# A change to a kernel

A Trainium2 kernel in raw Bass. Each change is traced through the code before it is run; then its result is given, and at the end why.

## The inputs

The reference program's inputs, by name, type and shape:

~~~text
L0_attn_a_x: float32 [4, 512, 128]
L0_attn_a_W1: float32 [128, 256]
L0_attn_a_b1: float32 [256]
L0_attn_a_W2: float32 [128, 256]
L0_attn_a_b2: float32 [256]
L0_attn_a_conv_w: float32 [256, 4]
L0_attn_a_conv_b: float32 [256]
L0_attn_a_A_log: float32 [256, 16]
L0_attn_a_x_proj_w: float32 [256, 96]
L0_attn_a_dt_proj_w: float32 [64, 256]
L0_attn_a_dt_proj_b: float32 [256]
L0_attn_a_D_skip: float32 [256]
L0_attn_a_Wo: float32 [256, 128]
L0_attn_a_bo: float32 [128]
L0_attn_b_Wqkv: float32 [384, 128]
L0_attn_b_bqkv: float32 [384]
L0_attn_b_Wd: float32 [128, 128]
L0_attn_b_bd: float32 [128]
L0_ffn_ln1_g: float32 [128]
L0_ffn_ln1_b: float32 [128]
L0_ffn_ln2_g: float32 [128]
L0_ffn_ln2_b: float32 [128]
L0_ffn_wq: float32 [128, 128]
L0_ffn_bq: float32 [128]
L0_ffn_wk: float32 [128, 128]
L0_ffn_bk: float32 [128]
L0_ffn_wv: float32 [128, 128]
L0_ffn_bv: float32 [128]
L0_ffn_wo: float32 [128, 128]
L0_ffn_bo: float32 [128]
L0_ffn_gate_w: float32 [128, 8]
L0_ffn_gate_b: float32 [8]
L0_ffn_w1: float32 [8, 128, 512]
L0_ffn_b1: float32 [8, 512]
L0_ffn_w2: float32 [8, 512, 128]
L0_ffn_b2: float32 [8, 128]
~~~

## The kernel

This version passes the check below. Parts that the changes do not touch are left out, as marked.

~~~python
from contextlib import ExitStack, contextmanager
import numpy as np
import concourse.bass as bass
import concourse.mybir as mybir
F32 = mybir.dt.float32
BF16 = mybir.dt.bfloat16
ALU = mybir.AluOpType
ACT = mybir.ActivationFunctionType
AX = mybir.AxisListType
P = 128
B, S, H = 4, 512, 128
T = B * S
# ... lines 13 to 15 left out
MLP, N_STATE, DT_RANK, CONV_K = 256, 16, 64, 4
HALVES = MLP // P
NH, HD = 16, 8
# ... lines 19 to 32 left out
def lay_out(inputs):
# ... lines 34 to 56 left out
    rows = {"m_bo": a("bo"), "f_bv": f("bv"), "f_bo": f("bo"), "gate_b": f("gate_b"),
# ... lines 58 to 82 left out
def vec(core, name, k=0, n=1):
# ... lines 84 to 88 left out
def load_phase(core, nc):
    loaded = core.sem("x_and_weights_loaded")
    with nc.Block() as block:
        @block.sync
        def _(sp):
            n = 0
            x_tiles = core.dram["in_L0_attn_a_x"].rearrange("b (n p) h -> p (b n) h", p=P)
            for dst, src in [(core.x[:, :, :], x_tiles)] + [(core.w[k], core.dram[k]) for k in core.w]:
                sp.dma_start(dst, src).then_inc(loaded, 16)
                n += 16
            sp.wait_ge(loaded, n)
# ... lines 100 to 102 left out
def mamba_phase(core, nc):
    sem, x_sb = core.sem, core.x
    with ExitStack() as ctx:
        def sb(name, shape, dt=F32):
            return ctx.enter_context(nc.sbuf_tensor("m_" + name, shape, dt))
        ps = ctx.enter_context(nc.psum_tensor("m_ps", [P, 8, 512], F32))
        XT, U_IN, G_IN, XP, DT = 0, 1, 3, 5, 6
# ... lines 110 to 124 left out
        part = sb("part", [32, S], BF16)
        rest = sb("rest", [32, 2, S])
# ... lines 127 to 143 left out
        s = {n: sem("m_" + n) for n in names.split()}
        W1, W2, Wx, Wdt, Wo = (core.w[n] for n in ("m_W1", "m_W2", "m_xp", "m_dt", "m_Wo"))
        FREE = {"b_sb": 1, "decay": 2, "drive": 2, "hC_out": 1, "y_ps": 2, "x_out": 1}
        with nc.Block() as block:
            @block.gpsimd
            def _(pool):
# ... lines 150 to 153 left out
                pool.sem_inc(s["drive_out"], FREE["drive"])
                with pool.Fori(0, B) as b:
                    now = bass.ds(b * S, S)
                    pool.wait_ge(s["du_out"], b + 1)
                    for n in range(N_STATE):
# ... lines 159 to 161 left out
                        pool.sem_inc(s["passed"], 1)
# ... lines 163 to 166 left out
            def _(act):
# ... lines 168 to 170 left out
                with act.Fori(0, B) as b:
# ... lines 172 to 182 left out
                    act.sem_inc(s["passed"], 1)
# ... lines 184 to 190 left out
                act.sem_inc(s["b_sb"], FREE["b_sb"])
                with act.Fori(0, B) as b:
                    now = bass.ds(b * S, S)
                    act.wait_ge(s["delta_out"], b + 1)
                    for n in range(N_STATE):
# ... lines 196 to 200 left out
                        act.sem_inc(s["passed"], 1)
# ... lines 202 to 206 left out
            def _(dve):
# ... lines 208 to 210 left out
                with dve.Fori(0, B) as b:
# ... lines 212 to 215 left out
                    dve.sem_inc(s["passed"], 1)
# ... lines 217 to 238 left out
                with dve.Fori(0, B) as b:
# ... lines 240 to 242 left out
                    src = ps[DT_RANK:DT_RANK + 2 * N_STATE, XP, :]
                    nc.vector.tensor_copy(part[:, :], src).then_inc(s["split"], 1)
                    dve.wait_ge(s["split"], 6 * b + 1)
                    nc.vector.tensor_copy(bc[0:32, now], part[:, :])
                    nc.vector.tensor_tensor(rest[:, 0, :], src, part[:, :], ALU.subtract).then_inc(s["split"], 1)
                    dve.wait_ge(s["split"], 6 * b + 2)
                    nc.vector.tensor_copy(part[:, :], rest[:, 0, :]).then_inc(s["split"], 1)
                    dve.wait_ge(s["split"], 6 * b + 3)
                    nc.vector.tensor_copy(bc[32:64, now], part[:, :]).then_inc(s["split"], 1)
                    nc.vector.tensor_tensor(rest[:, 1, :], rest[:, 0, :], part[:, :],
                                            ALU.subtract).then_inc(s["split"], 1)
                    dve.wait_ge(s["split"], 6 * b + 5)
                    nc.vector.tensor_copy(bc[64:96, now], rest[:, 1, :]).then_inc(s["split"], 1)
# ... lines 256 to 287 left out
                dve.sem_inc(s["scan_out"], FREE["decay"])
                dve.sem_inc(s["hC_out"], FREE["hC_out"])
                dve.sem_inc(s["x_out"], FREE["x_out"])
# ... lines 291 to 325 left out
            def _(pe):
# ... lines 327 to 338 left out
                with pe.Fori(0, B) as b:
# ... lines 340 to 350 left out
                    pe.wait_ge(s["split"], 6 * b + 6)
                    pe.wait_ge(s["z_out"], b + 1)
                pe.sem_inc(s["y_ps"], FREE["y_ps"])
                with pe.Fori(0, B) as b:
                    now = bass.ds(b * S, S)
                    def spread(bank, r):
                        return nc.tensor.matmul(ps[:, bank, :], core.pick[:, r:r + 1].to_broadcast([96, P]),
# ... lines 358 to 382 left out
def layer_norm_stats(nc, dve, pool_rstd, src, tiles, buf, s, pre, i):
    for t in range(tiles):
        last = nc.vector.bn_stats(buf["stats"][:, t, :], src(t))
    last.then_inc(s[pre + "_stats"], 1)
    dve.wait_ge(s[pre + "_stats"], i)
    dve.sem_inc(s["passed"], 1)
    for t in range(tiles):
        last = nc.vector.bn_aggr(buf["mv"][:, t, :], buf["stats"][:, t, :])
# ... lines 391 to 394 left out
    for t in range(tiles):
        last = nc.vector.tensor_scalar(buf["out"][:, t, :], src(t), buf["mv"][:, t, 0:1], buf["rstd"][:, t:t + 1],
                                       ALU.subtract, ALU.mult)
# ... lines 398 to 402 left out
LN_NAMES = ("stats", "mv", "var", "rstd", "done")
PARTS = 3
QK_ROWS = PARTS * PARTS * HD
SHIFT_ROWS = QK_ROWS + PARTS
# ... lines 407 to 412 stand in the diff
        def sb(name, shape, dt=F32):
            return ctx.enter_context(nc.sbuf_tensor(tag + name, shape, dt))
        ps = ctx.enter_context(nc.psum_tensor(tag + "ps", [P, 8, 512], F32))
        UP, MAXQ, SCORE, O_BANK, MISC, MOE2 = (0, 1), (2, 3), (0, 2), 4, 5, (6, 7)
# ... lines 417 to 420 left out
                     "out": sb(n + "out", [P, TPB, H])}
        hnT = sb("hnT", [P, S])
# ... lines 423 to 430 stand in the diff
        max_rest = sb("max_rest", [NH * TPB, 2, P])
        e_sb = sb("e", [P, 2, GROUP, S])
        o_raw = sb("o_raw", [P, S])
        z_inv = sb("z_inv", [P, TPB, GROUP])
        o_nat = sb("o_nat", [P, TPB, NH, HD])
# ... lines 436 to 442 left out
        onehotT = sb("onehotT", [E, S])
        mid = sb("mid", [P, 2, FT, S])
# ... lines 445 to 451 stand in the diff
        s = {n: core.sem(tag + n) for n in names.split()}
        s.update({n + m: core.sem(tag + n + m) for n in ("ln_", "ln2_") for m in LN_NAMES})
        w = core.w
        q_scr, k_scr, m_scr = core.q_scr, core.k_scr, core.m_scr
# ... lines 456 to 460 left out
        WITH_EXPERT = [range(e * HEADS_Q // (LAST_WITH + 1), (e + 1) * HEADS_Q // (LAST_WITH + 1))
                       if e <= LAST_WITH else () for e in range(E)]
        with nc.Block() as block:
            @block.gpsimd
            def _(pool):
                def early(b):
                    layer_norm_rstd(nc, pool, core, ln["ln0"], s, "ln", 2 * b + 1)
                    layer_norm_rstd(nc, pool, core, ln["ln1"], s, "ln", 2 * b + 2)
                    pool.wait_ge(s["qk_sb"], 2 * b + 2)
                    for j in range(PARTS):
                        src = qk[:, :, :] if j == 0 else rest[:, :, j - 1, :]
                        pool.sem_inc(s["passed"], 1)
                        nc.gpsimd.tensor_copy(part[:, :, j, :], src).then_inc(s["split"], 1)
                        pool.wait_ge(s["split"], b * (2 * PARTS - 1) + 2 * j + 1)
                        if j < PARTS - 1:
# ... lines 476 to 481 stand in the diff
                    layer_norm_rstd(nc, pool, core, ln["ln2"], s, "ln2", b + 1)
                layer_norm_rstd(nc, pool, core, ln["ln2"], s, "ln2", B)
            @block.sync
            def _(sp):
# ... lines 486 to 512 stand in the diff
                    shifts(b)
            @block.scalar
            def _(act):
                act.sem_inc(s["e_out"], 2)
                act.sem_inc(s["o_raw_out"], 1)
                def biased(b):
                    act.wait_ge(s["qk_ps"], b + 1)
                    for i, n in enumerate(("bq", "bk")):
                        nc.scalar.activation(qk[:, i, :], ps[:, MOE2[i], :], ACT.Identity,
                                             bias=vec(core, n)).then_inc(s["qk_sb"], 1)
                def attention(b, ahead):
# ... lines 524 to 527 left out
                    for q in range(STEPS):
                        act.wait_ge(s["pv_ps"], b * STEPS + q + 1)
                        for pair in range(PAIRS):
                            i = q * PAIRS + pair
                            act.wait_ge(s["s_ps"], b * STEPS * PAIRS + i + 1 + 1)
                            nc.scalar.activation(e_sb[:, q % 2, 2 * pair:2 * pair + 2, :],
                                                 ps[:, SCORE[i % 2]:SCORE[i % 2] + 2, :], ACT.Exp,
# ... lines 535 to 556 left out
                    attention(b, True)
                    experts(b)
                attention(B - 1, False)
# ... lines 560 to 566 stand in the diff
                dve.sem_inc(s["max_out"], 2)
                dve.sem_inc(s["acc_out"], 2)
                def norms(b):
# ... lines 570 to 572 left out
                def normed(b):
                    dve.wait_ge(s["hT_ps"], b + 1)
                    nc.vector.tensor_scalar(hnT[:, :], ps[:, MISC, :], vec(core, "ln1_g"), vec(core, "ln1_b"),
                                            ALU.mult, ALU.add).then_inc(s["hT_sb"], 1)
                def values(b):
                    dve.wait_ge(s["v_ps"], b + 1)
                    nc.vector.tensor_tensor(v_op[:, :, :, 0:HD],
                                            ps[:, MISC, :].rearrange("p (t h d) -> p t h d", t=TPB, d=HD),
                                            row(core, "f_bv").rearrange("p (h d) -> p h d", d=HD).unsqueeze(1)
                                            .to_broadcast([P, TPB, NH, HD]), ALU.add).then_inc(s["v_sb"], 1)
# ... lines 583 to 587 left out
                def minus_maxima(b):
# ... lines 589 to 592 left out
                    nc.vector.scalar_tensor_tensor(out=max_rest[:, 0, :], in0=minus, scalar=-1.0, in1=max_part[:, 0, :],
                                                   op0=ALU.mult, op1=ALU.subtract).then_inc(s["m_split"], 1)
# ... lines 595 to 597 left out
                    nc.vector.tensor_tensor(max_rest[:, 1, :], max_rest[:, 0, :], max_part[:, 1, :],
                                            ALU.subtract).then_inc(s["m_split"], 1)
                    dve.wait_ge(s["m_split"], 5 * b + 4)
                    nc.vector.tensor_copy(max_part[:, 2, :], max_rest[:, 1, :]).then_inc(s["m_split"], 1)
                def attention(b, ahead):
                    dve.wait_ge(s["ln_done"], 2 * b + 2)
                    nc.vector.tensor_tensor(x2[:, :, :], ln["ln0"]["out"][:, :, :],
                                            row(core, "f_bo").unsqueeze(1).to_broadcast([P, TPB, H]),
# ... lines 606 to 609 left out
                    for g in range(GROUPS):
                        dve.wait_ge(s["oT_ps"], b * GROUPS + g + 2)
                        o_ps = ps[:, MISC, :].rearrange("p (t h c) -> p t h c", t=TPB, c=HEAD_COLS)
                        nc.vector.reciprocal(z_inv[:, :, :], o_ps[:, :, :, HD]).then_inc(s["z_out"], 1)
                        dve.wait_ge(s["z_out"], b * GROUPS + g + 1)
                        nc.vector.tensor_tensor(o_nat[:, :, g * GROUP:(g + 1) * GROUP, :], o_ps[:, :, :, 0:HD],
                                                z_inv[:, :, :].unsqueeze(3).to_broadcast([P, TPB, GROUP, HD]),
# ... lines 617 to 619 left out
                def router(b):
# ... lines 621 to 630 left out
                    nc.vector.tensor_tensor(lg[:, :, :], ps[:, MISC, 0:TPB * E].rearrange("p (t e) -> p t e", t=TPB),
                                            row(core, "gate_b").unsqueeze(1).to_broadcast([P, TPB, E]),
# ... lines 633 to 636 left out
                    nc.vector.tensor_tensor(lg[:, :, :], lg[:, :, :], top[:, :].unsqueeze(2).to_broadcast([P, TPB, E]),
                                            ALU.is_equal).then_inc(s["tie_out"], 1)
                    dve.wait_ge(s["tie_out"], b + 1)
                    down_count = w["countdown"].unsqueeze(1).to_broadcast([P, TPB, E])
# ... lines 641 to 644 left out
                    nc.vector.tensor_tensor(onehot[:, :, :], down_count,
                                            first[:, :].unsqueeze(2).to_broadcast([P, TPB, E]),
                                            ALU.is_equal).then_inc(s["hot_out"], 1)
                def experts(b, ahead):
# ... lines 649 to 665 left out
                    dve.wait_ge(s["acc_out"], (b + 1) * (E + 1) + 2)
                    tiles = bass.ds(b * TPB, TPB)
                    nc.vector.tensor_tensor(x_sb[:, tiles, :], x_sb[:, tiles, :], acc[:, :, :],
                                            ALU.add).then_inc(s["x_out"], 1)
                norms(0)
                normed(0)
                values(0)
                maxima(0, range(HEADS_Q))
                minus_maxima(0)
                with dve.Fori(0, B - 1) as b:
                    attention(b, True)
                    router(b)
                    experts(b, True)
                attention(B - 1, False)
                router(B - 1)
                experts(B - 1, False)
# ... lines 682 to 688 stand in the diff
                def turn(src, done):
                    for t in range(TPB):
                        last = nc.tensor.transpose(ps[:, MISC, t * P:(t + 1) * P], src(t), core.ident[:, :])
                    last.then_inc(done, 1)
                def turn_normed(b):
                    pe.wait_ge(s["ln_done"], 2 * b + 2)
                    turn(lambda t: ln["ln1"]["out"][:, t, :], s["hT_ps"])
                def project(b):
                    pe.wait_ge(s["hT_sb"], b + 1)
                    for i, n in enumerate(("f_wq", "f_wk")):
                        last = nc.tensor.matmul(ps[:, MOE2[i], :], w[n], hnT[:, :], start=True, stop=True)
                    last.then_inc(s["qk_ps"], 1)
                def project_values(b):
                    for t in range(TPB):
                        last = nc.tensor.matmul(ps[:, MISC, t * H:(t + 1) * H], hnT[:, t * P:(t + 1) * P], w["f_wv"],
                                                start=True, stop=True)
                    last.then_inc(s["v_ps"], 1)
# ... lines 706 to 713 stand in the diff
                def turn_maxima(b):
                    pe.wait_ge(s["v_sb"], b + 1)
                    pe.wait_ge(s["max_out"], (b + 1) * HEADS_Q + 2)
                    pe.sem_inc(s["passed"], 1)
                    nc.tensor.transpose(ps[0:HEADS_Q, MISC, 0:P], row_max[:, :, :].rearrange("p h t -> p (h t)"),
                                        core.ident[:, :]).then_inc(s["mT_ps"], 1)
                def attention(b, ahead):
                    pe.wait_ge(s["m_loaded"], 16 * (b + 1))
                    def scores(q):
                        g, t = q // TPB, q % TPB
                        for pair in range(PAIRS):
                            i = q * PAIRS + pair
# ... lines 726 to 733 stand in the diff
                        pe.wait_ge(s["e_out"], b * STEPS * PAIRS + (q + 1) * PAIRS + 2)
                        if t == 0:
# ... lines 736 to 776 left out
                def experts(b, ahead):
                    def up(e, f):
# ... lines 779 to 781 left out
                        nc.tensor.matmul(ps[:, UP[i % 2], :], w1[:, e, f * P:(f + 1) * P], h2T[:, :],
                                         start=True, stop=True).then_inc(s["up_ps"], 1)
                    def down(e, t):
# ... lines 785 to 788 left out
                        for f in range(FT):
                            last = nc.tensor.matmul(ps[:, MOE2[e % 2], t * H:(t + 1) * H],
                                                    mid[:, e % 2, f, t * P:(t + 1) * P], w2[:, e, f, :],
# ... lines 792 to 794 left out
                    pe.wait_ge(s["weights_in"], 32)
# ... lines 796 to 834 left out
def delta_phase(core, nc):
    x_sb = core.x
    with ExitStack() as ctx:
        def sb(name, shape, dt=F32):
            return ctx.enter_context(nc.sbuf_tensor("d_" + name, shape, dt))
        ps = ctx.enter_context(nc.psum_tensor("d_ps", [P, 8, 512], F32))
        SCORE, MISC, WIDE, Z_BANK, ZT_BANK = (0, 1, 2, 3), 5, (6, 7), (4, 6), (5, 7)
# ... lines 842 to 845 left out
        early = sb("early", [P, 9 * S])
        qk, swap, rest = (early[:, i * S:(i + 2) * S].rearrange("p (i s) -> p i s", i=2) for i in (0, 2, 7))
        part = early[:, 4 * S:7 * S].bitcast(BF16).rearrange("p (i j s) -> p i j s", i=2, j=PARTS)
        e_blk, m_blk, prod, xz_blk = (early[:, i * S:(i + 2) * S].rearrange("p (t i j) -> p t i j", t=TPB, i=BLK)
# ... lines 850 to 852 left out
        k_op = shared[0:96, 0:NH * S // 2].bitcast(BF16).rearrange("p (h s) -> p h s", h=NH)
        vn = sb("vn", [P, TPB, NH, HD])
        row_max = sb("row_max", [P, NH, TPB])
        max_part = sb("max_part", [NH * TPB, PARTS, P], BF16)
# ... lines 857 to 873 left out
        q_op = late[0:96, NH * S // 2:].bitcast(BF16).rearrange("p (h s) -> p h s", h=NH)
        names = ("passed set hT_ps hT_sb qk_ps qk_sb swapped rot1 rot2 rot3 split parts_stored q_loaded k_loaded v_ps v_sb "
# ... lines 876 to 878 left out
                 "o_ps bias_out x_out").split()
# ... lines 880 to 883 left out
        q_scr, k_scr, m_scr = core.q_scr, core.k_scr, core.m_scr
# ... lines 885 to 887 left out
        FREE_SCORES = len(SCORE)
        BLK_STEPS = 2 * (BLK - 1)
# ... lines 890 to 897 left out
            return ps[:, TURN[half], 0:GROUPS // 2 * P]
        with nc.Block() as block:
            @block.gpsimd
            def _(pool):
                nc.gpsimd.memset(xT[:, :, :, :], 0.0).then_inc(s["set"], 1)
                def early(b):
                    layer_norm_rstd(nc, pool, core, ln, s, "ln", b + 1)
                    pool.wait_ge(s["rot3"], b + 1)
                    for j in range(PARTS):
                        src = qk[:, :, :] if j == 0 else rest[:, :, :]
                        pool.sem_inc(s["passed"], 1)
                        nc.gpsimd.tensor_copy(part[:, :, j, :], src).then_inc(s["split"], 1)
                        pool.wait_ge(s["split"], b * (2 * PARTS - 1) + 2 * j + 1)
                        if j < PARTS - 1:
                            nc.gpsimd.tensor_tensor(rest[:, :, :], src, part[:, :, j, :],
                                                    ALU.subtract).then_inc(s["split"], 1)
                            pool.wait_ge(s["split"], b * (2 * PARTS - 1) + 2 * j + 2)
                def mask(b):
                    pool.wait_ge(s["e_stored"], 16 * BLKS * (b + 1))
                    pool.wait_ge(s["sums_out"], NH * (b + 1))
                    for hd in range(NH):
                        nc.gpsimd.tensor_tensor(e_nat[:, hd, :, :], e_nat[:, hd, :, :],
                                                w["off_blocks"].unsqueeze(1).to_broadcast([P, TPB, P]),
                                                ALU.mult).then_inc(s["masked"], 1)
                early(0)
                with pool.Fori(0, B - 1) as b:
                    mask(b)
                    pool.wait_ge(s["x_stored"], 16 * (b + 1))
                    early(b + 1)
                mask(B - 1)
            @block.sync
            def _(sp):
# ... lines 930 to 949 stand in the diff
                    sp.wait_ge(s["m_split"], 5 * (b + 1))
                    sp.dma_start(m_scr[b].rearrange("j r s -> r j s"), max_part[:, :, :]).then_inc(s["m_stored"], 16)
                    sp.wait_ge(s["m_stored"], 16 * (b + 1))
                    sp.dma_start(q_op[QK_ROWS:SHIFT_ROWS, :, :],
# ... lines 954 to 986 left out
            def _(act):
                act.sem_inc(s["e_out"], FREE_SCORES)
                def early(b):
                    act.wait_ge(s["hT_ps"], b + 1)
                    nc.scalar.copy(hT[:, :], ps[:, MISC, :]).then_inc(s["hT_sb"], 1)
                    act.wait_ge(s["qk_ps"], b + 1)
                    for i, n in enumerate(("dbq", "dbk")):
                        nc.scalar.activation(qk[:, i, :], ps[:, WIDE[i], :], ACT.Identity,
                                             bias=vec(core, n)).then_inc(s["qk_sb"], 1)
# ... lines 996 to 1041 left out
            def _(dve):
# ... lines 1043 to 1049 left out
                dve.sem_inc(s["max_out"], FREE_SCORES)
                swap_pairs = [i ^ 1 if i % HD < 2 else i for i in range(32)]
                def early(b):
                    layer_norm_stats(nc, dve, None, lambda t: x_sb[:, b * TPB + t, :], TPB, ln, s, "ln", b + 1)
                    dve.wait_ge(s["qk_sb"], 2 * b + 2)
                    dve.sem_inc(s["passed"], 1)
                    nc.vector.stream_shuffle(swap[:, :, :], qk[:, :, :], swap_pairs).then_inc(s["swapped"], 1)
                    dve.wait_ge(s["swapped"], b + 1)
                    nc.vector.tensor_tensor(qk[:, :, :], qk[:, :, :], w["cos"].unsqueeze(1).to_broadcast([P, 2, S]),
                                            ALU.mult).then_inc(s["rot1"], 1)
                    nc.vector.tensor_tensor(swap[:, :, :], swap[:, :, :], w["sin"].unsqueeze(1).to_broadcast([P, 2, S]),
                                            ALU.mult).then_inc(s["rot2"], 1)
                    dve.wait_ge(s["rot1"], b + 1)
                    dve.wait_ge(s["rot2"], b + 1)
                    nc.vector.tensor_tensor(qk[:, :, :], qk[:, :, :], swap[:, :, :], ALU.add).then_inc(s["rot3"], 1)
                    dve.wait_ge(s["rot3"], b + 1)
                    nc.vector.tensor_tensor(swap[:, 0, :], qk[:, 0, :], qk[:, 1, :], ALU.mult).then_inc(s["prod_out"], 1)
                def maxima(b):
                    dve.wait_ge(s["v_ps"], b + 1)
                    nc.vector.tensor_tensor(vn[:, :, :, :],
                                            ps[:, MISC, :].rearrange("p (t h d) -> p t h d", t=TPB, d=HD),
                                            row(core, "d_bv").rearrange("p (h d) -> p h d", d=HD).unsqueeze(1)
                                            .to_broadcast([P, TPB, NH, HD]), ALU.add).then_inc(s["v_sb"], 1)
# ... lines 1073 to 1075 left out
                    for i in range(HEADS_Q):
                        n = (i % TPB + 1) * P
                        dve.wait_ge(s["max_ps"], b * HEADS_Q + i + 1)
                        nc.vector.tensor_reduce(row_max[:, i // TPB, i % TPB:i % TPB + 1],
                                                ps[:, SCORE[i % FREE_SCORES], 0:n], AX.X, ALU.max).then_inc(s["max_out"], 1)
                    dve.wait_ge(s["max_out"], (b + 1) * HEADS_Q + FREE_SCORES)
                    dve.wait_ge(s["sii_sb"], b + 1)
                    nc.vector.tensor_tensor(sii[:, :, :], sii[:, :, :], row_max[:, :, :].rearrange("p h t -> p t h"),
                                            ALU.subtract).then_inc(s["diff_out"], 1)
# ... lines 1085 to 1088 left out
                    nc.vector.scalar_tensor_tensor(out=max_rest[:, 0, :], in0=minus, scalar=-1.0, in1=max_part[:, 0, :],
                                                   op0=ALU.mult, op1=ALU.subtract).then_inc(s["m_split"], 1)
# ... lines 1091 to 1093 left out
                    nc.vector.tensor_tensor(max_rest[:, 1, :], max_rest[:, 0, :], max_part[:, 1, :],
                                            ALU.subtract).then_inc(s["m_split"], 1)
                    dve.wait_ge(s["m_split"], 5 * b + 4)
                    nc.vector.tensor_copy(max_part[:, 2, :], max_rest[:, 1, :]).then_inc(s["m_split"], 1)
                def blocks(b):
                    dve.wait_ge(s["eii_out"], b + 1)
                    dve.wait_ge(s["v_sb"], b + 1)
# ... lines 1101 to 1116 left out
                    done = b * (BLK_STEPS + 2)
# ... lines 1118 to 1121 left out
                    nc.vector.tensor_tensor(m_blk[:, :, :, :], e_blk[:, :, :, :],
                                            zi_blk[:, :, :].unsqueeze(3).to_broadcast([P, TPB, BLK, BLK]),
                                            ALU.mult).then_inc(s["blk_step"], 1)
                    for i in range(1, BLK):
                        dve.wait_ge(s["blk_step"], done + 2 * i - 1)
                        nc.vector.tensor_tensor(prod[:, :, 0:i, 0:i], xT_blk[:, :, 0:i, 0:i],
                                                m_blk[:, :, i, 0:i].unsqueeze(2).to_broadcast([P, TPB, i, i]),
                                                ALU.mult).then_inc(s["blk_step"], 1)
                        dve.wait_ge(s["blk_step"], done + 2 * i)
                        nc.vector.tensor_reduce(xT_blk[:, :, 0:i, i], prod[:, :, 0:i, 0:i], AX.X,
                                                ALU.add).then_inc(s["blk_step"], 1)
                    dve.wait_ge(s["blk_step"], done + BLK_STEPS + 1)
                    nc.vector.tensor_tensor(xz_blk[:, :, :, :], xT_blk[:, :, :, :],
                                            zi_blk[:, :, :].unsqueeze(3).to_broadcast([P, TPB, BLK, BLK]),
                                            ALU.mult).then_inc(s["blk_step"], 1)
                def solve(b):
                    tiles = bass.ds(b * TPB, TPB)
                    dve.wait_ge(s["ln_done"], b + 1)
                    nc.vector.tensor_tensor(x_sb[:, tiles, :], x_sb[:, tiles, :],
                                            row(core, "d_bd").unsqueeze(1).to_broadcast([P, TPB, H]),
# ... lines 1142 to 1147 left out
                    for t in range(TPB):
# ... lines 1149 to 1151 left out
                        if t == 0:
                            dve.wait_ge(s["v_out"], b + 1)
                            nc.vector.tensor_copy(g_nat[:, :, 0:HD], vn[:, t, :, :]).then_inc(s["gn_sb"], 2)
                        else:
# ... lines 1156 to 1158 left out
                            for half in range(2):
                                dve.wait_ge(s["gn_ps"], earlier + half + 1)
                                nc.vector.tensor_tensor(
                                    g_nat[:, heads[half], 0:HD], vn[:, t, heads[half], :],
                                    turn_bank(half).rearrange("p (h c) -> p h c", c=HEAD_COLS)[:, :, 0:HD],
# ... lines 1164 to 1169 left out
                        dve.sem_inc(s["passed"], 1)
                        with dve.Fori(1, BLKS) as k:
                            for half in range(2):
                                dve.wait_ge(s["at_ps"], 2 * (first + k) + half + 1)
                                nc.vector.tensor_tensor(of_half(aT, half), step_bank(half), of_half(xg, half),
                                                        ALU.add).then_inc(s["at_sb"], 1)
                    add_output(TPB - 1)
                early(0)
                with dve.Fori(0, B - 1) as b:
                    maxima(b)
                    blocks(b)
                    early(b + 1)
                    solve(b)
                maxima(B - 1)
# ... lines 1184 to 1186 left out
            def _(pe):
                pe.wait_ge(s["set"], 4)
                def turn(src, done, n=TPB, bank=MISC):
                    for t in range(n):
                        last = nc.tensor.transpose(ps[:, bank, t * P:(t + 1) * P], src(t), core.ident[:, :])
                    last.then_inc(done, 1)
                def early(b):
                    pe.wait_ge(s["ln_done"], b + 1)
                    turn(lambda t: ln["out"][:, t, :], s["hT_ps"])
                    pe.wait_ge(s["hT_sb"], b + 1)
                    for i in range(2):
                        last = nc.tensor.matmul(ps[:, WIDE[i], :], w["d_wqkv"][:, i * H:(i + 1) * H], hT[:, :],
                                                start=True, stop=True)
                    last.then_inc(s["qk_ps"], 1)
                def maxima(b):
# ... lines 1202 to 1204 left out
                    last.then_inc(s["v_ps"], 1)
                    pe.wait_ge(s["prod_out"], b + 1)
                    pe.wait_ge(s["v_sb"], b + 1)
                    for t in range(TPB):
# ... lines 1209 to 1216 stand in the diff
                        bank = SCORE[i % FREE_SCORES]
                        pe.wait_ge(s["max_out"], b * HEADS_Q + i + 1)
                        nc.tensor.matmul(ps[:, bank, 0:n], q_op[0:QK_ROWS, hd, t * P:(t + 1) * P],
                                         k_op[0:QK_ROWS, hd, 0:n], start=True, stop=False)
# ... lines 1221 to 1223 left out
                    pe.sem_inc(s["passed"], 1)
                    nc.tensor.transpose(ps[0:HEADS_Q, MISC, 0:P], row_max[:, :, :].rearrange("p h t -> p (h t)"),
                                        core.ident[:, :]).then_inc(s["mT_ps"], 1)
                def scores(b):
                    pe.wait_ge(s["m_loaded"], 16 * (b + 1))
                    def of_head(hd):
                        q, k = q_op[0:SHIFT_ROWS, hd, :], k_op[0:SHIFT_ROWS, hd, :]
                        i = b * SCORES + 3 * hd
                        pe.wait_ge(s["e_out"], i + 1)
                        nc.tensor.matmul(ps[:, SCORE[3 * hd % FREE_SCORES], 0:3 * P], k[:, 0:P], q[:, P:S],
                                         start=True, stop=True).then_inc(s["s_ps"], 1)
                        pe.wait_ge(s["e_out"], i + 2)
                        bank = SCORE[(3 * hd + 1) % FREE_SCORES]
# ... lines 1237 to 1240 left out
                        bank = SCORE[(3 * hd + 2) % FREE_SCORES]
# ... lines 1242 to 1275 left out
                    pe.sem_inc(s["passed"], 1)
# ... lines 1277 to 1279 left out
                def solve(b):
# ... lines 1281 to 1292 left out
                    def side_by_side(half, lhs, rhs, done):
# ... lines 1294 to 1299 left out
                        last.then_inc(done, 1)
                    def turn_half(half, src, done):
                        for j, g in enumerate(groups_of(half)):
                            last = nc.tensor.transpose(ps[:, TURN[half], j * P:(j + 1) * P], src[:, g, :], core.ident[:, :])
                        last.then_inc(done, 1)
# ... lines 1305 to 1356 left out
                early(0)
                with pe.Fori(0, B - 1) as b:
                    maxima(b)
                    scores(b)
                    early(b + 1)
# ... lines 1362 to 1378 left out
    core.sem = allocate
    yield
    core.sem = nc.alloc_semaphore
    nc.clear_and_free_semaphores(handles)
    nc.all_engine_barrier()
def build(nc, arrays, layers=(0, 1, 2, 3)):
    core = Core()
    with ExitStack() as ctx:
        core.sem = nc.alloc_semaphore
        core.dram = {}
        for name, a in arrays.items():
            core.dram[name] = nc.dram_tensor(name, a.shape, mybir.dt.from_np(a.dtype), kind="ExternalInput").ap()
        core.out = nc.dram_tensor("out_0", [B, S, H], F32, kind="ExternalOutput").ap()
        def keep(name, shape, dt=F32):
            return ctx.enter_context(nc.sbuf_tensor(name, shape, dt))
        core.x = keep("x", [P, TILES, H])[:, :, :]
        core.minus_half = keep("minus_half", [P, TPB])[:, :]
        core.w = {}
        mamba_weights = ExitStack()
        later = ("in_L0_attn_a_x", "ones", "f_w1", "f_w2")
        for name, a in sorted(arrays.items(), key=lambda item: item[0].startswith("m_")):
            if name not in later:
                core.w[name] = (mamba_weights if name.startswith("m_") else ctx).enter_context(nc.sbuf_tensor("sb_" + name, list(a.shape), mybir.dt.from_np(a.dtype)))[
# ... lines 1402 to 1408 stand in the diff
        core.z_scr = nc.dram_tensor("z_scr", [B, BLKS, NH, TPB, BLK], F32, kind="Internal").ap()
        load_phase(core, nc)
# ... lines 1411 to 1432 left out
~~~

## The check

Each version is built for the chip and then run in the instruction-level simulator with its race detector on. The run must end, and the outputs must be finite and agree with the reference within bounds. A version can fail by a data race, a semaphore race, a deadlock, NaN or inf, wrong values, a read of memory that it has not written, or a refusal by the build. The simulator fills memory that was never written with NaN and refuses most reads of bytes that still belong to an earlier tile. The race detector takes semaphore waits and drains, with what follows from them, as order. Queue order serves between TensorE's matmuls and transposes, except in the row-tile case below; on another engine it does not order a compute instruction's write after an earlier compute instruction's read, whatever the distance. It also counts as data races, when nothing orders them, two engines on one PSUM bank and 32-partition quadrant, reads included; two matmuls from different row tiles of one tiling mode into one bank and quadrant; and two Pool instructions in which different Q7 cores both read or both write the same 16 partitions, the cores being counted from each operand's start partition. A wait on an engine's compute instruction covers its earlier compute instructions. Most reads of SBUF or PSUM bytes last written under another tensor's name are refused, padding included.

## Change 1, to the kernel above

~~~diff
--- before.py
+++ after.py
@@ -407,6 +407,14 @@
 HEAD_COLS = 32
 GROUP = P // HEAD_COLS
 GROUPS = NH // GROUP
+def load_operand(sp, operand, parts, which, loaded):
+    for i in range(PARTS):
+        rows = operand[i * PARTS * HD:(i + 1) * PARTS * HD, :, :]
+        if which == 0:
+            source = parts[i:i + 1].to_broadcast([PARTS, HD, NH, S]).rearrange("j d h s -> j d (h s)")
+        else:
+            source = parts.rearrange("j d h s -> (j d) h s")
+        sp.dma_start(rows, source).then_inc(loaded, 16)
 def ffn_phase(core, nc, tag):
     x_sb = core.x
     with ExitStack() as ctx:
@@ -423,8 +431,8 @@
         qk = sb("qk", [P, 2, S])
         part = sb("part", [P, 2, PARTS, S], BF16)
         rest = sb("rest", [P, 2, 2, S])
-        q_op = sb("q_op", [96, NH, S], BF16)
-        k_op = sb("k_op", [96, NH, S], BF16)
+        q_op = sb("q_op", [P, NH, S], BF16)
+        k_op = sb("k_op", [P, NH, S], BF16)
         v_op = sb("v_op", [P, TPB, NH, HEAD_COLS])
         row_max = sb("row_max", [P, NH, TPB])
         max_part = sb("max_part", [NH * TPB, PARTS, P], BF16)
@@ -445,7 +453,7 @@
         acc = sb("acc", [P, TPB, H])
         w1 = sb("w1", [P, E, F])
         w2 = sb("w2", [P, E, FT, H])
-        names = ("passed weights_in ones_set v_zeroed hT_ps hT_sb qk_ps qk_sb split v_ps v_sb parts_stored q_loaded k_loaded "
+        names = ("passed weights_in rows_zeroed ones_in v_zeroed hT_ps hT_sb qk_ps qk_sb split v_ps v_sb parts_stored q_loaded k_loaded "
                  "max_ps max_out mT_ps m_split m_stored m_loaded s_ps e_out pv_ps o_raw_out oT_ps z_out o_out "
                  "on_ps on_sb wo_ps x2_step x2_out h2_ps h2_sb lg_ps lg_out top_out tie_out rank_out pick_out hot_out "
                  "hotT_ps hotT_sb b2_ps acc_out up_ps mid_out down_ps x_out")
@@ -476,6 +484,8 @@
                             nc.gpsimd.tensor_tensor(rest[:, :, j, :], src, part[:, :, j, :],
                                                     ALU.subtract).then_inc(s["split"], 1)
                             pool.wait_ge(s["split"], b * (2 * PARTS - 1) + 2 * j + 2)
+                nc.gpsimd.memset(q_op[QK_ROWS // 32 * 32:, :, :], 0.0).then_inc(s["rows_zeroed"], 1)
+                nc.gpsimd.memset(k_op[QK_ROWS // 32 * 32:, :, :], 0.0).then_inc(s["rows_zeroed"], 1)
                 early(0)
                 with pool.Fori(0, B - 1) as b:
                     early(b + 1)
@@ -486,27 +496,25 @@
                 def operands(b):
                     sp.wait_ge(s["split"], (b + 1) * (2 * PARTS - 1))
                     for i, scr in enumerate((q_scr, k_scr)):
-                        sp.dma_start(scr[b].rearrange("j r s -> r j s"), part[:, i, :, :]).then_inc(s["parts_stored"], 16)
-                    sp.wait_ge(s["parts_stored"], 32 * (b + 1))
+                        for j in range(PARTS):
+                            sp.dma_start(scr[b, j].rearrange("d h s -> h d s"), part[:, i, j, :]).then_inc(s["parts_stored"], 16)
+                    sp.wait_ge(s["parts_stored"], 16 * 2 * PARTS * (b + 1))
                     sp.wait_ge(s["s_ps"], b * STEPS * PAIRS + 1)
-                    for i in range(PARTS):
-                        for j in range(PARTS):
-                            r = (i * PARTS + j) * HD
-                            sp.dma_start(q_op[r:r + HD, :, :],
-                                         q_scr[b, i].rearrange("(h d) s -> d h s", d=HD)).then_inc(s["q_loaded"], 16)
-                            sp.dma_start(k_op[r:r + HD, :, :],
-                                         k_scr[b, j].rearrange("(h d) s -> d h s", d=HD)).then_inc(s["k_loaded"], 16)
+                    load_operand(sp, q_op, q_scr[b], 0, s["q_loaded"])
+                    load_operand(sp, k_op, k_scr[b], 1, s["k_loaded"])
                 def shifts(b):
                     sp.wait_ge(s["m_split"], 5 * (b + 1))
                     sp.dma_start(m_scr[b].rearrange("j r s -> r j s"), max_part[:, :, :]).then_inc(s["m_stored"], 16)
                     sp.wait_ge(s["m_stored"], 16 * (b + 1))
                     sp.dma_start(q_op[QK_ROWS:SHIFT_ROWS, :, :],
                                  m_scr[b].rearrange("j (h t) s -> j h (t s)", t=TPB)).then_inc(s["m_loaded"], 16)
-                sp.wait_ge(s["ones_set"], 1)
+                sp.dma_start(w1[:, :, :], core.dram["f_w1"]).then_inc(s["weights_in"], 16)
+                sp.dma_start(w2[:, :, :, :], core.dram["f_w2"]).then_inc(s["weights_in"], 16)
+                sp.wait_ge(s["rows_zeroed"], 2)
+                sp.dma_start(k_op[QK_ROWS:SHIFT_ROWS, :, :],
+                             core.dram["ones"].rearrange("j (h s) -> j h s", h=NH)).then_inc(s["ones_in"], 16)
                 sp.sem_inc(s["s_ps"], 1)
                 operands(0)
-                sp.dma_start(w1[:, :, :], core.dram["f_w1"]).then_inc(s["weights_in"], 16)
-                sp.dma_start(w2[:, :, :, :], core.dram["f_w2"]).then_inc(s["weights_in"], 16)
                 shifts(0)
                 with sp.Fori(1, B) as b:
                     operands(b)
@@ -560,7 +568,6 @@
                 experts(B - 1)
             @block.vector
             def _(dve):
-                nc.vector.memset(k_op[64:96, :, :], 1.0).then_inc(s["ones_set"], 1)
                 nc.vector.memset(v_op[:, :, :, :], 0.0).then_inc(s["v_zeroed"], 1)
                 dve.wait_ge(s["v_zeroed"], 1)
                 nc.vector.memset(v_op[:, :, :, HD:HD + 1], 1.0).then_inc(s["v_zeroed"], 1)
@@ -682,7 +689,7 @@
             @block.tensor
             def _(pe):
                 pe.wait_ge(s["v_zeroed"], 2)
-                pe.wait_ge(s["ones_set"], 1)
+                pe.wait_ge(s["ones_in"], 16)
                 pe.sem_inc(s["pv_ps"], 2)
                 pe.sem_inc(s["oT_ps"], 1)
                 pe.sem_inc(s["down_ps"], 2)
@@ -706,8 +713,8 @@
                 def for_maximum(b, i):
                     hd, t = i // TPB, i % TPB
                     if i == 0:
-                        pe.wait_ge(s["q_loaded"], 16 * PARTS * PARTS * (b + 1))
-                        pe.wait_ge(s["k_loaded"], 16 * PARTS * PARTS * (b + 1))
+                        pe.wait_ge(s["q_loaded"], 16 * PARTS * (b + 1))
+                        pe.wait_ge(s["k_loaded"], 16 * PARTS * (b + 1))
                     pe.wait_ge(s["max_out"], b * HEADS_Q + i + 1)
                     nc.tensor.matmul(ps[:, MAXQ[i % 2], :], q_op[0:QK_ROWS, hd, t * P:(t + 1) * P],
                                      k_op[0:QK_ROWS, hd, :], start=True, stop=True).then_inc(s["max_ps"], 1)
@@ -726,8 +733,8 @@
                             pe.wait_ge(s["e_out"], b * STEPS * PAIRS + i + 1)
                             for k in range(2):
                                 hd = g * GROUP + 2 * pair + k
-                                last = nc.tensor.matmul(ps[:, SCORE[i % 2] + k, :], k_op[0:SHIFT_ROWS, hd, t * P:(t + 1) * P],
-                                                        q_op[0:SHIFT_ROWS, hd, :], start=True, stop=True)
+                                last = nc.tensor.matmul(ps[:, SCORE[i % 2] + k, :], k_op[:, hd, t * P:(t + 1) * P],
+                                                        q_op[:, hd, :], start=True, stop=True)
                             last.then_inc(s["s_ps"], 1)
                     def weighted(q):
                         g, t = q // TPB, q % TPB
@@ -930,20 +937,13 @@
                 def parts_to_dram(b):
                     sp.wait_ge(s["split"], (b + 1) * (2 * PARTS - 1))
                     for i, scr in enumerate((q_scr, k_scr)):
-                        sp.dma_start(scr[b].rearrange("j r s -> r j s"), part[:, i, :, :]).then_inc(s["parts_stored"], 16)
-                    sp.wait_ge(s["parts_stored"], 32 * (b + 1))
+                        for j in range(PARTS):
+                            sp.dma_start(scr[b, j].rearrange("d h s -> h d s"), part[:, i, j, :]).then_inc(s["parts_stored"], 16)
+                    sp.wait_ge(s["parts_stored"], 16 * 2 * PARTS * (b + 1))
                 def q_operand(b):
-                    for i in range(PARTS):
-                        for j in range(PARTS):
-                            r = (i * PARTS + j) * HD
-                            sp.dma_start(q_op[r:r + HD, :, :],
-                                         q_scr[b, i].rearrange("(h d) s -> d h s", d=HD)).then_inc(s["q_loaded"], 16)
+                    load_operand(sp, q_op, q_scr[b], 0, s["q_loaded"])
                 def k_operand(b):
-                    for i in range(PARTS):
-                        for j in range(PARTS):
-                            r = (i * PARTS + j) * HD
-                            sp.dma_start(k_op[r:r + HD, :, :],
-                                         k_scr[b, j].rearrange("(h d) s -> d h s", d=HD)).then_inc(s["k_loaded"], 16)
+                    load_operand(sp, k_op, k_scr[b], 1, s["k_loaded"])
                     sp.dma_start(k_op[QK_ROWS:SHIFT_ROWS, :, :],
                                  core.dram["ones"].rearrange("j (h s) -> j h s", h=NH)).then_inc(s["k_loaded"], 16)
                 def blocks(b):
@@ -1209,8 +1209,8 @@
                         last = nc.tensor.matmul(ps[:, MISC, t * NH:(t + 1) * NH], swap[:, 0, t * P:(t + 1) * P],
                                                 w["head_sum"], start=True, stop=True)
                     last.then_inc(s["sii_ps"], 1)
-                    pe.wait_ge(s["q_loaded"], 16 * PARTS * PARTS * (b + 1))
-                    pe.wait_ge(s["k_loaded"], 16 * (PARTS * PARTS + 1) * (b + 1))
+                    pe.wait_ge(s["q_loaded"], 16 * PARTS * (b + 1))
+                    pe.wait_ge(s["k_loaded"], 16 * (PARTS + 1) * (b + 1))
                     for i in range(HEADS_Q):
                         hd, t = i // TPB, i % TPB
                         n = (t + 1) * P
@@ -1402,7 +1402,7 @@
                     tuple(slice(None) for _ in a.shape)]
         core.vec, core.rows, core.ident = core.w["vec"], core.w["rows"], core.w["ident"]
         core.pick = core.w["pick"]
-        core.q_scr, core.k_scr = (nc.dram_tensor(n, [B, PARTS, P, S], BF16, kind="Internal").ap() for n in ("q_scr", "k_scr"))
+        core.q_scr, core.k_scr = (nc.dram_tensor(n, [B, PARTS, HD, NH, S], BF16, kind="Internal").ap() for n in ("q_scr", "k_scr"))
         core.m_scr = nc.dram_tensor("m_scr", [B, PARTS, NH * TPB, P], BF16, kind="Internal").ap()
         core.e_scr = nc.dram_tensor("e_scr", [B, BLKS, NH, TPB, BLK, BLK], F32, kind="Internal").ap()
         core.x_scr = nc.dram_tensor("x_scr", [B, BLKS, NH, TPB, BLK, BLK], F32, kind="Internal").ap()
~~~

### Trace

1. Hunks in order.
- New `load_operand`: three DMAs of 24 rows each (`PARTS * HD`) from `parts`, shape [3, 8, 16, 512], into `operand`; a broadcast source for q, a merged source for k.
- ffn `q_op`, `k_op`: 96 to 128 partitions.
- Semaphore `ones_set` replaced by `rows_zeroed`, `ones_in`.
- Pool: two memsets of rows `72 // 32 * 32 = 64` to 127 of `q_op`, `k_op`.
- ffn SP: six stores to scratch, `parts_stored` 96 per batch, `load_operand`, weight loads moved to the front, ones DMA into `k_op[72:75]`.
- DVE: memset of `k_op[64:96]` removed.
- PE: wait on `ones_in`.
- PE: `q_loaded`, `k_loaded` waits become 48 per batch.
- PE: score matmuls contract over 128 rows.
- delta SP: same stores and loads.
- delta PE: waits 48 and 64 per batch.
- `q_scr`, `k_scr` become [B, 3, 8, 16, 512].

2. Scratch layout. `scr[b, j].rearrange("d h s -> h d s")` is [16, 8, 512] with steps 512, 8192, 1; the source `part[:, i, j, :]` is [128, 512]. The old load read the partition as `(h d)`, so partition p = 8h + d lands at element d·8192 + h·512. For p = 0: d 0, h 0. For p = 77: h 9, d 5. For p = 127: h 15, d 7. Each element is named once, 65536 on both sides, with 512-element runs. Does the builder accept a three-dimensional destination against a two-dimensional source? The Trainium skill does not say; the element order matches.

3. Operand rows. Old layout: row `(i * PARTS + j) * HD + d` held q part i and k part j. New q: `parts[i:i + 1].to_broadcast([PARTS, HD, NH, S])` gives, for i = 0, rows 0 to 23 three copies of part 0; i = 2 gives rows 48 to 71 from part 2. New k: `"j d h s -> (j d) h s"` gives rows 24i + 8j + d from part j; the merge is legal as the j step 65536 equals 8 × 8192. The `(h s)` merge is contiguous, 16 × 512. Both agree with the old rows. The Trainium skill, DMA: Bandwidth & Descriptors, permits a repeating source and forbids only a repeating destination; it adds that a leading broadcast of 3 limits the engine count, which costs speed only. Descriptor counts are far below 65,535. The q source is [3, 8, 8192] against a destination [24, 16, 512]: equal counts, same order.

4. Semaphore counts, ffn. `parts_stored`: six DMAs, 96 per batch; waits 96, 192, 384 for b = 0, 1, 3. The next batch's stores are issued by the same SP after that wait, so each wait equals everything issued. `q_loaded`: 48 per batch; PE waits 48, 96, 192. Can batch 1's loads fill batch 0's wait of 48? They sit behind `sp.wait_ge(s["s_ps"], b * STEPS * PAIRS + 1)`, which needs all of batch 0's score matmuls, and those follow the `q_loaded` wait in PE's stream. That closes it, and also orders the reload of rows 0 to 71 after the last read. `weights_in` still totals 32, from the same two DMAs; `w1` and `w2` are written earlier, and the phase boundary ends in `nc.all_engine_barrier()`, which the DMAs follow in either position.

5. Memsets on Pool. Operand `q_op[64:, :, :]`: SBUF, 64 partitions starting at 64, 8192 bf16 per partition; legal memory for Pool. Do the two memsets race under the Q7 rule? They write different tensors, and both start at partition 64, so partitions 64 to 79 fall to the same core in each. The next Pool work is `early(0)`, starting with `layer_norm_rstd`, whose body is left out. Counted from start 0, partitions 64 to 79 belong to core 4 there, against core 0 in the memsets. The tensors differ (`rstd`, `part`, `rest`), so no bytes are shared. Are they ordered all the same? The printed `tensor_copy(part...)` follows `pool.wait_ge(s["qk_sb"], 2)`, whose chain runs PE `project` after `pe.wait_ge(s["ones_in"], 16)`, after the ones DMA, after `sp.wait_ge(s["rows_zeroed"], 2)`. So the printed Pool instructions are ordered after both memsets. The `layer_norm_rstd` instructions have no printed order against the memsets; they conflict only if the rule were applied across unrelated tensors.

6. `rows_zeroed`. Two increments of 1, one wait for 2 on SP: only the full count meets it. Writers of rows 64 to 127 afterwards: the ones DMA (rows 72 to 74 of `k_op`), `load_operand` i = 2 (rows 48 to 71, overlapping 64 to 71), and `shifts` (rows 72 to 74 of `q_op`). All are issued by SP after the wait. The overlap of rows 64 to 71 is thereby ordered.

7. Score matmul over 128 rows. Rows 0 to 71: loaded, covered by the waits in `for_maximum(b, 0)`, earlier on PE. `k_op` 72 to 74: `ones_in` at 16, waited at PE's start. `q_op` 72 to 74: `pe.wait_ge(s["m_loaded"], 16 * (b + 1))`. Rows 75 to 127: zero in both operands, written under the names `q_op` and `k_op`, ordered through `rows_zeroed` then `ones_in`. Products there are 0 × 0, so the sum equals the 75-row one. The old memset gave 1.0 in rows 72 to 74; the `ones` array is taken with the identical expression in the delta phase into a bf16 `k_op` from SP, so its dtype and shape [3, 8192] fit. Both K = 72 and K = 128 start at partition 0; no second row tile appears.

8. Removed block. The DVE memset carried `ones_set`; its waits were on SP and PE, both replaced. Does a deadlock arise? The memsets are Pool's first instructions and wait on nothing; SP then issues the ones DMA and `sp.sem_inc(s["s_ps"], 1)`; PE's start waits for that DMA and for `v_zeroed`, which DVE's own memsets raise. No cycle forms. One more name adds one semaphore per ffn phase.

9. Space. Going from 96 to 128 partitions leaves 16 KiB per partition for each operand, and the allocation reserves those bytes on all partitions already. No growth.

10. Delta phase. `parts_stored` again 96 per batch. `q_loaded` 48 per batch; `k_loaded` three loads plus the ones DMA, 64 per batch, and the wait `16 * (PARTS + 1) * (b + 1)` gives 64, 128, 256. `q_op` and `k_op` there stay 96-row views and are read only to row 74, all written as before. The callers of `q_operand` and `k_operand`, and any further waits on these semaphores, are left out; the diff does not alter their position.

11. Weighing. Layout, counts and zero fill all agree on the printed lines. The remaining exposure is the builder's treatment of the DMA shape pairs in steps 2 and 3, and the unordered `layer_norm_rstd` work beside the memsets; neither is shown to fail. The riskiest new access is the matmul read of rows 75 to 127 and the loads over rows 64 to 71, closed by `sp.wait_ge(s["rows_zeroed"], 2)` and `pe.wait_ge(s["ones_in"], 16)`. The version is expected to pass.

Verdict before the run: it passes the check (chance of passing: 66 in 100).

### Result

The version failed with a data race.

~~~text
RaceCondition: Serialization hazard (Pool instruction with Q7 core 0 writing SBUF partitions 64-79 then Pool instruction with Q7 core 4 writing SBUF partitions 64-79): the earlier instruction is Pool instruction #78 and engine Pool is only synchronized with Pool instructions through #76 when the current instruction issues; two Q7 cores both reading, or both writing, the same 16 SBUF partitions at the same time can corrupt data and hang the Pool engine (seen on trn2 hardware). Make the Pool engine wait for the earlier instruction's completion before it issues the current one.
Earlier instruction:
I-1070 :  PL Memset out=[dt.bfloat16@f1_k_op_set+524288:[[8192, 64], [1, 8192]]] mode=Const constant=0  update:S[f1_rows_zeroed]++1
Current instruction:
I-1072 :  PL TensorTensor wait:S[f1_ln_var]>=1 out=[dt.float32@f1_ln0rstd_set:[[4, 128], [1, 4]]] in=[dt.float32@f1_ln0var_set:[[4, 128], [1, 4]], dt.float32@minus_half_set:[[4, 128], [1, 4]]] op=AluOpType.pow  update:S[f1_ln_rstd]++1
~~~

## Trying a fix

Step 5 found the pair: the memsets, counted from partition 64, put core 0 on partitions 64-79, where `layer_norm_rstd` uses core 4, and nothing orders them. The detector does apply the rule across tensors: #78 (`k_op` memset) is unordered before the `pow`. Pool must wait for `rows_zeroed` itself.

~~~diff
--- before.py
+++ after.py
@@ -487,4 +487,5 @@
                 nc.gpsimd.memset(q_op[QK_ROWS // 32 * 32:, :, :], 0.0).then_inc(s["rows_zeroed"], 1)
                 nc.gpsimd.memset(k_op[QK_ROWS // 32 * 32:, :, :], 0.0).then_inc(s["rows_zeroed"], 1)
+                pool.wait_ge(s["rows_zeroed"], 2)
                 early(0)
                 with pool.Fori(0, B - 1) as b:
~~~

Both memsets raise `rows_zeroed` by 1 and nothing else does, so a wait for 2 orders both before every later Pool instruction. They wait on no other engine, so no deadlock arises, and SP's wait for the same count is unaffected. The memsets share core 0 on partitions 64-79. The delta memset of `xT` starts at partition 0. The remaining risk is a later fault in the changed loads or the 128-row matmuls that the first stop hid. Chance of passing: 87 in 100.

The patched version passed the check.

The run confirms that a Pool wait for both memsets removes the hazard, and that the 128-row matmuls and new loads pass; the patched version was not run on a chip. The patch cures the fault: Pool itself waits for both memsets before the first `layer_norm_rstd`. By the rule, zeroing all of both operands from partition 0 would match the cores instead. That `xT` starts at partition 0 rests on its left-out allocation.

## Why change 1 failed

The deciding rule comes from the check's description and the message: two Pool instructions in which different cores, counted from each operand's start, both read or both write the same 16 partitions need a wait or an explicit drain between them, in any tensor. In the original kernel's ffn phase no Pool instruction preceded that `layer_norm_rstd`; the memset of `k_op` was on DVE. The message says that the overlap can corrupt data and hang the engine on trn2. The Trainium skill, GPSIMD Engine Reference, agrees that consecutive Pool instructions are no barrier between cores.

The trace in hindsight. Step 5 found the pair and dismissed it with "they conflict only if the rule were applied across unrelated tensors". That assumed the rule needs shared bytes, while the check's wording names only "the same 16 partitions".

The printed code was enough to expect the hazard, although the body of `layer_norm_rstd` is left out: the call comes before `pool.wait_ge(s["qk_sb"], 2 * b + 2)`, and `buf["rstd"][:, t:t + 1]` scales tiles of 128 partitions.

Step 11 repeated the error with "neither is shown to fail", and named the wrong access as riskiest. Its other doubt, the builder's treatment of the DMA shape pairs, was not what failed: the patched version keeps those pairs and passes. The semaphore counts of steps 4 and 10 recount correctly.

To carry over. When a change adds or moves a Pool instruction, or changes where its operand starts, compare its core-to-partition mapping with that of every Pool instruction not ordered against it by a wait or a drain, whatever tensors they touch. Where different cores both write or both read the same 16 partitions, look for a wait on Pool itself, either for the earlier instruction's semaphore or for something that follows from it, or for an explicit drain of Pool between them. A wait on SP orders Pool only if Pool later waits for something that follows from it.
